# A change to a kernel

A Trainium2 kernel in Tile for eight cores. Each change is traced through the code before it is run; then its result is given, and at the end why.

## The inputs

From the reference program:

~~~python
kernel_name = 'mk_conv_preact_d2_conv_nchw64_d5a6e7'
~~~

The reference program's inputs, by name, type and shape, before any split over the cores:

~~~text
x: bfloat16 [8, 64, 256, 256]
L0_conv_w_LL: bfloat16 [64, 64]
L0_conv_b_LL: bfloat16 [64]
L0_conv_w_LH: bfloat16 [64, 64]
L0_conv_b_LH: bfloat16 [64]
L0_conv_w_HL: bfloat16 [64, 64]
L0_conv_b_HL: bfloat16 [64]
L0_conv_w_HH: bfloat16 [64, 64]
L0_conv_b_HH: bfloat16 [64]
L1_conv_weights1: bfloat16 [64, 64, 32, 32]
L1_conv_weights2: bfloat16 [64, 64, 32, 32]
~~~

## The kernel

This version passes the check below.

~~~python
import math
import ml_dtypes
import numpy as np
from concourse import bass, mybir
from concourse.libnrt import ArmIdentity
from concourse.kernels.custom_comms.operand import get_peer_info
_CORES = ("core_a", "core_b", "hbm")
_RANK_ARM = {a.logical: a for a in (ArmIdentity(k, n=128) for k in range(128))}
BF = mybir.dt.bfloat16
F32 = mybir.dt.float32
ALU = mybir.AluOpType
ACT = mybir.ActivationFunctionType
NB = 8
XR = 6
def input_shard_spec():
    return {
        "x": (None, None, _CORES, None),
        "L1_conv_weights1": (None, None, None, _CORES),
        "L1_conv_weights2": (None, None, None, _CORES),
    }
def _tables():
    n = np.arange(256)
    end = (n == 0) | (n == 255)
    eps_n = np.where(end, 1.0, 2.0)
    low = np.arange(32)
    kk = np.concatenate([low, 224 + low])
    eps_k = np.where((kk == 0) | (kk == 255), 1.0, 2.0)
    cos_l = np.cos(np.pi * n[:, None] * low[None, :] / 255.0)
    cos_k = np.cos(np.pi * n[:, None] * kk[None, :] / 255.0)
    dwf = eps_n[:, None] * cos_l
    dw = np.stack([dwf, dwf[n ^ 1]], 1).reshape(2, 128, 64).transpose(1, 0, 2)
    b01 = np.stack([dwf[0::2].sum(0), dwf[1::2].sum(0)])
    b3 = np.concatenate([-b01.sum(0, keepdims=True), b01]).reshape(3, 8, 4).transpose(0, 2, 1)
    b3 = np.repeat(b3[:, :, :, None], 16, 3).reshape(3, 512).astype(np.float32)
    dh = (eps_n[:, None] * cos_k).reshape(128, 2, 64)
    ck = (cos_k * eps_k[None, :]).T.reshape(2, 2, 16, 128, 2).transpose(1, 0, 2, 4, 3)
    cl = (cos_l * np.where(low == 0, 1.0, 2.0)[None, :]).T
    bf = ml_dtypes.bfloat16
    sgn = np.array([1.0, -1.0])
    mix = np.zeros((2, 64, 2, 2, 2, 64), np.float32)
    bc = np.zeros((4, 2, 3), np.float32)
    for s2 in range(2):
        for a in range(2):
            for eh in range(2):
                for ew in range(2):
                    mix[s2, :, a, eh, ew, :] = 0.25 * sgn[s2 * eh] * sgn[a * ew] * np.eye(64)
                    bc[2 * a + s2, eh, 1 + ew] = 0.5 * sgn[s2 * eh] * sgn[a * ew]
    w1 = np.zeros((128, 774), np.float32)
    w1[:, 0:512] = mix.reshape(128, 512)
    w1[:, 512:640] = np.eye(128)
    w1[:4, 640:646] = bc.reshape(4, 6)
    w2 = np.zeros((128, 640), np.float32)
    w1[:, 646:774] = dw.reshape(128, 128)
    w2[:, 0:128] = dh.reshape(128, 128)
    w2[:64, 128:384] = ck.reshape(64, 256)
    w2[:32, 384:640] = cl
    f = np.zeros((128, 132), np.float32)
    p = np.arange(128)
    f[:, 0:128] = ((p[:, None] % 64) // 2 == (p[None, :] % 64) // 2)
    for q in range(128):
        if q % 32 < 16:
            f[q, 128 + q % 2] = 1.0 / 32.0
            f[q, 130 + q % 2] = 1.0 / (32.0 * 4096.0)
    dc = np.zeros((8, 128, 1), np.float32)
    dc[0, :64, 0] = 510.0 * 510.0
    return w1.astype(bf), w2.astype(bf), f, dc, b3
def kernel(tc, ins, outs):
    nc = tc.nc
    out = outs[0]
    x = ins["x"]
    pid = nc.partition_id()
    t_w1, t_w2, t_f, t_dc, t_b3 = _tables()
    d_w1 = nc.inline_tensor(t_w1, name="tab_w1")
    d_w2 = nc.inline_tensor(t_w2, name="tab_w2")
    d_f = nc.inline_tensor(t_f, name="tab_f")
    d_b3 = nc.inline_tensor(t_b3, name="tab_b3")
    d_dc = nc.inline_tensor(t_dc, name="tab_dc")
    with (
        tc.tile_pool(name="cst", bufs=1) as cst,
        tc.tile_pool(name="wk", bufs=2) as wk,
        tc.tile_pool(name="one", bufs=1) as one,
        tc.tile_pool(name="pb", bufs=2, space=bass.MemoryType.PSUM) as pb,
        tc.tile_pool(name="ps", bufs=2, space=bass.MemoryType.PSUM) as ps,
    ):
        w1t = cst.tile([128, 774], BF, name="w1t")
        w2t = cst.tile([128, 640], BF, name="w2t")
        fc = cst.tile([128, 132], F32, name="fc")
        dcm = cst.tile([128, 1], F32, name="dcm")
        wl1 = cst.tile([128, 64, 128], BF, name="wl1")
        wm = cst.tile([128, 2, 128], F32, name="wm")
        wsum = cst.tile([128, 128], F32, name="wsum")
        bconst = cst.tile([128, 2], F32, name="bconst")
        wn = cst.tile([128, 2, 64], BF, name="wn")
        eps_t = cst.tile([128, 1], F32, name="eps_t")
        b4 = cst.tile([4, 64], BF, name="b4")
        csrc = cst.tile([1, 64], BF, name="csrc")
        cdst = cst.tile([8, NB, 64], BF, name="cdst")
        xb = [cst.tile([128, 16, 256], BF, name=f"xb{i}") for i in range(XR)]
        slots_d = cst.tile([128, 3, 4096], BF, name="slots_d")
        slots_x = [cst.tile([128, 4, 4096], BF, name=f"slots_x{i}") for i in range(2)]
        sg = [cst.tile([128, 2, 128], F32, name=f"sg{i}") for i in range(2)]
        yr = [cst.tile([128, 4, 2, 64], BF, name=f"yr{i}") for i in range(4)]
        b3 = cst.tile([3, 512], F32, name="b3")
        bc3 = cst.tile([3, 128], F32, name="bc3")
        mr3 = [cst.tile([128, 3], F32, name=f"mr3{i}") for i in range(2)]
        gall = [cst.tile([128, 16, 2, 64], BF, name=f"gall{i}") for i in range(3)]
        tz = [cst.tile([128, 64, 2, 2], BF, name=f"tz{i}") for i in range(2)]
        acc = [cst.tile([128, 2, 8], F32, name=f"acc{i}") for i in range(2)]
        mix = w1t[:, 0:512].rearrange("p (a e f) -> p a e f", a=2, e=2)
        idb = w1t[:, 512:640]
        bcf = w1t[0:4, 640:646].rearrange("p (h d) -> p h d", h=2)
        dw = w1t[:, 646:774].rearrange("p (c l) -> p c l", c=2)
        dh = w2t[:, 0:128].rearrange("p (d k) -> p d k", d=2)
        ck = w2t[0:64, 128:384].rearrange("p (d u) -> p d u", d=2)
        cl = w2t[:, 384:640]
        gm = fc[:, 0:128]
        wmode = wl1
        def load_x(b, n=1):
            t = xb[b % XR]
            s = 16 // n
            for j in range(n):
                for d in range(2):
                    nc.sync.dma_start(
                        out=t[64 * d : 64 * d + 64, s * j : s * j + s],
                        in_=x[b].rearrange("c (u d) w -> d c u w", d=2)[d][:, s * j : s * j + s],
                    )
        nc.gpsimd.memset(eps_t[:], 1e-5)
        warm = cst.tile([128, 1], F32, name="warm")
        nc.scalar.activation(out=warm[:], in_=eps_t[:], func=ACT.Sqrt)
        load_x(0, 2)
        for s, nm in enumerate("LL LH HL HH".split()):
            nc.gpsimd.dma_start(out=wn[64 * (s % 2) : 64 * (s % 2) + 64, s // 2], in_=ins["L0_conv_w_" + nm][:, :])
            nc.gpsimd.dma_start(out=b4[s : s + 1, :], in_=ins["L0_conv_b_" + nm][:].rearrange("(p o) -> p o", p=1))
        nc.gpsimd.dma_start(out=dcm[:], in_=d_dc[bass.ds(pid, 1), :, :].rearrange("r p o -> p (r o)"))
        nc.sync.dma_start(out=fc[:], in_=d_f[:, :])
        nc.sync.dma_start(out=w1t[:], in_=d_w1[:, :])
        nc.sync.dma_start(out=b3[:], in_=d_b3[:, :])
        load_x(1, 2)
        nc.sync.dma_start(out=w2t[:], in_=d_w2[:, :])
        def behind(ap):
            nc.sync.keepalive_nop([nc.sync.lower_ap(ap)])
        raw = [xb[XR - 2], xb[XR - 1]]
        prev = w2t[:]
        for o in range(2):
            for h, nm in enumerate(("L1_conv_weights1", "L1_conv_weights2")):
                behind(prev)
                prev = raw[o][64 * h : 64 * h + 64]
                nc.sync.dma_start(out=prev, in_=ins[nm][:, 32 * o : 32 * o + 32].rearrange("i o k l -> i o (k l)"))
        for b in range(2, XR - 2):
            for d in range(2):
                behind(prev)
                prev = xb[b][64 * d : 64 * d + 64]
                nc.sync.dma_start(out=prev, in_=x[b].rearrange("c (u d) w -> d c u w", d=2)[d])
        for i in range(2):
            nc.gpsimd.memset(tz[i][:], 0.0)
            nc.gpsimd.memset(acc[i][:], 0.0)
            nc.gpsimd.memset(mr3[i][:], 0.0)
        nc.gpsimd.memset(csrc[:], 0.0)
        for i in range(3):
            nc.vector.memset(gall[i][:], 0.0)
        recv = [t[:] for t in (slots_d, *slots_x, *sg, *yr, *gall, cdst)]
        with (
            tc.collective(replica_groups=[list(range(8))], shared_outs=recv, sems=10 * NB) as cc,
            tc.manual_schedule(engines={mybir.EngineType.PE, mybir.EngineType.DVE, mybir.EngineType.Activation, mybir.EngineType.Pool, mybir.EngineType.SP}),
        ):
            e1, e2, ey, e3, ec, ls, pd0, pd1, px0, px1 = (cc.sems[i * NB : (i + 1) * NB] for i in range(10))
            flight = []
            def stats_send(st, b, which, sem):
                pst = ps.tile([128, 512], F32, name="sm")
                nc.tensor.matmul(pst[0:2, 0:128], lhsT=st[:], rhs=gm, start=True, stop=True)
                so = wk.tile([2, 128], F32, name=f"so{which}")
                nc.vector.tensor_copy(out=so[:], in_=pst[0:2, 0:128])
                q = 32 * (b % 4)
                dst = sg[which][q : q + 16, b // 4, :]
                n = cc.remote_dma_broadcast_einops(dst, so[:], remote_sem=sem, repeat="R p f -> S (R p) f")
                cc.wait_inc(sem, n, acquire=[dst])
            def stats_recv(b, which):
                q = 32 * (b % 4)
                pst = ps.tile([128, 512], F32, name="sm")
                sel = fc[q : q + 16, 128 + 2 * which : 130 + 2 * which]
                nc.tensor.matmul(pst[:, 0:2], lhsT=sg[which][q : q + 16, b // 4, :], rhs=sel, start=True, stop=True)
                ms = wk.tile([128, 2], F32, name=f"ms{which}")
                nc.vector.tensor_copy(out=ms[:], in_=pst[:, 0:2])
                r = wk.tile([128, 1], F32, name=f"r{which}")
                nc.vector.scalar_tensor_tensor(out=r[:], in0=ms[:, 0:1], scalar=ms[:, 0:1], in1=ms[:, 1:2], op0=ALU.mult, op1=ALU.subtract)
                nc.vector.tensor_scalar(out=r[:], in0=r[:], scalar1=0.0, scalar2=None, op0=ALU.min)
                nc.scalar.activation(out=r[:], in_=r[:], func=ACT.Sqrt, bias=eps_t[:], scale=-1.0)
                nc.vector.reciprocal(out=r[:], in_=r[:])
                return ms, r
            def spectrum(b):
                t = xb[b % XR]
                sp = spec[b] = wk.tile([128, 2, 4, 8, 16], BF, name="spec", bufs=3)
                for uh in range(2):
                    xts = []
                    for wc in range(2):
                        xt = one.tile([128, 8, 128], BF, name="xt", bufs=4)
                        xts.append(xt)
                        pt = pb.tile([128, 8, 128], BF, name="pt")
                        for u in range(8):
                            nc.tensor.transpose(pt[:, u], t[:, 8 * uh + u, 128 * wc : 128 * wc + 128], idb)
                        if wc and b:
                            nc.vector.tensor_copy(out=xt[:], in_=pt[:])
                        else:
                            nc.scalar.copy(out=xt[:], in_=pt[:])
                        yield
                    pd_ = ps.tile([128, 512], F32, name="sm")
                    pv = pd_[:].rearrange("p (u f) -> p u f", u=8)
                    for u in range(8):
                        for wc in range(2):
                            nc.tensor.matmul(pv[:, u], lhsT=xts[wc][:, u, :], rhs=dw[:, wc], start=wc == 0, stop=wc == 1)
                    for i in range(2):
                        nc.scalar.copy(
                            out=sp[:, i, :, :, 8 * uh : 8 * uh + 8],
                            in_=pd_[:].rearrange("p (u t s j) -> p t j s u", u=8, t=2, s=8)[:, i])
                    yield
            def s1(b):
                t = xb[b % XR]
                st6 = wk.tile([128, 8, 6], F32, name="st6")
                for i in range(8):
                    nc.vector.bn_stats(out=st6[:, i, :], in_=t[:, 2 * i : 2 * i + 2, :].rearrange("p u w -> p (u w)"))
                    yield
                st = wk.tile([128, 2], F32, name="st1")
                nc.vector.bn_aggr(out=st[:], in_=st6[:].rearrange("p a b -> p (a b)"))
                nc.vector.scalar_tensor_tensor(out=st[:, 1:2], in0=st[:, 0:1], scalar=st[:, 0:1], in1=st[:, 1:2], op0=ALU.mult, op1=ALU.add)
                stats_send(st, b, 0, e1[b])
                yield
            def prep_weights():
                pst = ps.tile([128, 512], F32, name="sm")
                pw = pst[:, 0:256].rearrange("p (e h o) -> p e h o", e=2, h=2)
                for dy in range(2):
                    for eh in range(2):
                        for a in range(2):
                            nc.tensor.matmul(pw[64 * dy : 64 * dy + 64, :, eh ^ dy, :], lhsT=wn[:, a, :], rhs=mix[:, a, eh, :], start=a == 0, stop=a == 1)
                for h in range(2):
                    nc.tensor.matmul(pst[64 * h : 64 * h + 64, 256:258], lhsT=b4[:], rhs=bcf[:, h, 1:3], start=True, stop=True)
                    nc.tensor.matmul(pst[0:3, 384 + 64 * h : 448 + 64 * h], lhsT=bcf[:, h, :], rhs=b4[:], start=True, stop=True)
                nc.scalar.copy(out=wm[:].rearrange("p a b -> p (a b)"), in_=pst[:, 0:256])
                nc.scalar.copy(out=bconst[:], in_=pst[:, 256:258])
                nc.scalar.copy(out=bc3[:], in_=pst[0:3, 384:512])
                nc.gpsimd.tensor_tensor(out=wsum[:], in0=wm[:, 0], in1=wm[:, 1], op=ALU.add)
            def s2(b):
                t = xb[b % XR]
                ms, r = stats_recv(b, 0)
                yield
                a = wk.tile([128, 2, 128], BF, name="a")
                nc.vector.tensor_scalar(out=a[:], in0=wm[:], scalar1=r[:], scalar2=None, op0=ALU.mult)
                mr = mr3[b % 2]
                nc.vector.tensor_tensor(out=mr[:, 0:1], in0=ms[:, 0:1], in1=r[:], op=ALU.mult)
                pst = ps.tile([128, 512], F32, name="sm")
                nc.tensor.matmul(pst[:, 0:1], lhsT=wsum[:], rhs=mr[:, 0:1], start=True, stop=True)
                nc.tensor.matmul(pst[0:3, 128:256], lhsT=mr[:], rhs=wsum[:], start=True, stop=True)
                mwr = wk.tile([128, 1], F32, name="mwr")
                nc.vector.tensor_copy(out=mwr[:], in_=pst[:, 0:1])
                bias = wk.tile([128, 2], F32, name="bias")
                nc.vector.tensor_scalar(out=bias[:], in0=bconst[:], scalar1=mwr[:], scalar2=None, op0=ALU.subtract)
                row = wk.tile([3, 128], F32, name="row")
                nc.vector.tensor_tensor(out=row[:], in0=pst[0:3, 128:256], in1=bc3[:], op=ALU.add)
                ac = acc[b % 2]
                def group(g):
                    xv = t[:, 4 * g : 4 * g + 4, :].rearrange("p u (v d) -> p d u v", d=2)
                    bigs = [pb.tile([128, 512], F32, name="big", bufs=4) for _ in range(2)]
                    for dx in range(2):
                        for k in range(2):
                            nc.tensor.matmul(bigs[dx][:], lhsT=a[:, dx ^ k, :], rhs=xv[:, k], start=k == 0, stop=(k == 1 and dx == 0))
                        if dx:
                            nc.tensor.matmul(bigs[dx][:], lhsT=idb, rhs=xv[:, dx], start=False, stop=True)
                    for dx in range(2):
                        src = bigs[dx][:].rearrange("p (u v) -> p u v", u=4)
                        ao = ac[:, 0, 2 * g + dx : 2 * g + dx + 1]
                        if dx:
                            nc.scalar.activation(out=xv[:, dx], in_=src, func=ACT.Identity, bias=bias[:, dx : dx + 1], scale=1.0, accum_out=ao)
                        else:
                            nc.vector.scalar_tensor_tensor(out=xv[:, dx], in0=src, scalar=bias[:, dx : dx + 1], in1=xv[:, dx], op0=ALU.add, op1=ALU.add, accum_out=ao)
                def square(g):
                    junk = one.tile([128, 1024], BF, name="junk")
                    v = t[:, 4 * g : 4 * g + 4, :].rearrange("p u w -> p (u w)")
                    if b == 0 and g % 2:
                        nc.vector.scalar_tensor_tensor(out=junk[:], in0=v, scalar=1.0, in1=v, op0=ALU.mult, op1=ALU.mult, accum_out=ac[:, 1, g : g + 1])
                    else:
                        nc.scalar.activation(out=junk[:], in_=v, func=ACT.Square, accum_out=ac[:, 1, g : g + 1])
                yield
                group(0)
                yield
                group(1)
                square(0)
                yield
                sp = spec[b]
                py = ps.tile([128, 512], F32, name="sm")
                for j in range(4):
                    o = py[:, 128 * j : 128 * j + 128]
                    z0, z1 = (sp[:, i, j].rearrange("p s u -> p (s u)") for i in range(2))
                    nc.tensor.matmul(o, lhsT=z0, rhs=a[:, 0, :], start=True, stop=False)
                    nc.tensor.matmul(o, lhsT=z1, rhs=a[:, 1, :], start=False, stop=False)
                    nc.tensor.matmul(o, lhsT=z0, rhs=idb, start=False, stop=False)
                    nc.tensor.matmul(o, lhsT=b3[:, 128 * j : 128 * j + 128], rhs=row[:], start=False, stop=True)
                ys = wk.tile([128, 512], BF, name="ys")
                nc.vector.tensor_copy(out=ys[:], in_=py[:])
                n = cc.remote_dma_broadcast_einops(
                    yr[b % 4][:].rearrange("p j d o -> p (j d o)"), ys[:], remote_sem=ey[b],
                    rearrange="R (S u) f -> S (R u) f", sizes={"S": 8, "u": 16})
                cc.wait_inc(ey[b], n, acquire=[yr[b % 4][:]])
                square(1)
                yield
                group(2)
                yield
                group(3)
                square(2)
                yield
                square(3)
                st = wk.tile([128, 2], F32, name="st2")
                nc.vector.tensor_reduce(out=st[:], in_=ac[:], op=ALU.add, axis=mybir.AxisListType.X)
                stats_send(st, b, 1, e2[b])
                yield
            def s3(b):
                y = yr[b % 4]
                ms, r = stats_recv(b, 1)
                yield
                pst = ps.tile([128, 512], F32, name="sm")
                for l in range(4):
                    for h in range(2):
                        for d in range(2):
                            nc.tensor.matmul(
                                pst[64 * h : 64 * h + 64, 32 * l : 32 * l + 32],
                                lhsT=y[:, l, d, :], rhs=dh[:, d, 32 * h : 32 * h + 32],
                                start=d == 0, stop=d == 1)
                md = wk.tile([128, 1], F32, name="md")
                nc.vector.tensor_tensor(out=md[:], in0=ms[:, 0:1], in1=dcm[:], op=ALU.mult)
                z = tz[b % 2]
                zv = z[:].rearrange("p (k l) m h -> p k l m h", l=4)
                for h in range(2):
                    q = slice(64 * h, 64 * h + 64)
                    src = pst[q, 0:128].rearrange("p (l m k) -> p k l m", l=4, m=2)
                    nc.vector.tensor_scalar(out=zv[q, :, :, :, h], in0=src, scalar1=r[q], scalar2=None, op0=ALU.mult)
                nc.vector.tensor_scalar(out=z[0:64, 0, 0, 0:1], in0=pst[0:64, 0:1], scalar1=md[0:64], scalar2=r[0:64], op0=ALU.subtract, op1=ALU.mult)
                yield
                pf = ps.tile([128, 512], F32, name="sm")
                for m in range(64):
                    nc.tensor.matmul(pf[:, 4 * m : 4 * m + 4], lhsT=wmode[:, m, :], rhs=z[:, m].rearrange("p m h -> p (m h)"), start=True, stop=True)
                f = wk.tile([128, 4, 4, 16], BF, name="f")
                nc.vector.tensor_copy(out=f[:], in_=pf[:, 0:256].rearrange("p (k l j) -> p l j k", k=16, l=4))
                yield
                ptt = pb.tile([128, 8, 128], BF, name="pt")
                for l in range(4):
                    nc.tensor.transpose(ptt[0:64, l, :], f[:, l].rearrange("p j k -> p (j k)"), idb)
                ft = wk.tile([64, 4, 64], BF, name="ft")
                tv = ptt[:, 0:4, :].rearrange("p l (o m) -> p m l o", m=2)
                nc.vector.tensor_copy(out=ft[0:32], in_=tv[0:32, 0])
                nc.scalar.copy(out=ft[32:64], in_=tv[32:64, 1])
                yield
                pg = ps.tile([128, 512], F32, name="sm")
                gs = wk.tile([128, 2, 4, 64], BF, name="gs")
                for d in range(2):
                    nc.tensor.matmul(pg[:, 256 * d : 256 * d + 256], lhsT=ck[:, d, :], rhs=ft[:].rearrange("p l o -> p (l o)"), start=True, stop=True)
                nc.scalar.copy(out=gs[:, 0].rearrange("p l o -> p (l o)"), in_=pg[:, 0:256])
                nc.vector.tensor_copy(out=gs[:, 1].rearrange("p l o -> p (l o)"), in_=pg[:, 256:512])
                ga = gall[b % 3]
                if b:
                    nc.gpsimd.keepalive_nop([nc.gpsimd.lower_ap(gall[(b - 1) % 3][0:32])])
                if b >= 2:
                    nc.gpsimd.clobber_nop([nc.gpsimd.lower_ap(gall[(b + 1) % 3][0:32])])
                n = 0
                for d in range(2):
                    n += cc.remote_dma_broadcast_einops(
                        ga[0:32, :, d, :], gs[:, d], remote_sem=e3[b],
                        rearrange="R (S u) l o -> S (R l) u o", sizes={"S": 8, "u": 16})
                cc.wait_inc(e3[b], n, acquire=[ga[0:32]])
                yield
            def s4(b):
                t = xb[b % XR]
                ga = gall[b % 3]
                for g in range(4):
                    for h in range(2):
                        big = pb.tile([128, 2, 256], F32, name="big", bufs=4)
                        for i in range(2):
                            u = 4 * g + 2 * h + i
                            if h:
                                nc.tensor.matmul(big[:, i, :], lhsT=idb, rhs=t[:, u, :], start=True, stop=False)
                            nc.tensor.matmul(big[:, i, :], lhsT=ga[:, u].rearrange("p d o -> p (d o)"), rhs=cl, start=h == 0, stop=True)
                        dst = t[:, 4 * g + 2 * h : 4 * g + 2 * h + 2, :]
                        if h:
                            nc.scalar.copy(out=dst, in_=big[:])
                        else:
                            nc.vector.tensor_tensor(out=dst, in0=big[:], in1=dst, op=ALU.add)
                    yield
            def credit(b):
                nc.gpsimd.clobber_nop([nc.gpsimd.lower_ap(slots_d[:]), nc.gpsimd.lower_ap(slots_x[b % 2][:])])
                n = cc.remote_dma_broadcast_einops(cdst[:, b, :], csrc[:], remote_sem=ec[b], repeat="R p f -> S (R p) f")
                cc.wait_inc(ec[b], n, acquire=[cdst[:, b, :]])
                nc.gpsimd.clobber_nop([nc.gpsimd.lower_ap(cdst[:, b, :])])
            def write(b, src, r, u0, u1):
                us = 0.091 * (u1 - u0)
                for d in range(2):
                    ahead, k = 0.0, len(flight)
                    while k and ahead < 3.0:
                        k -= 1
                        ahead += flight[k][1]
                    if ahead >= 3.0 and k:
                        nc.sync.clobber_nop([nc.sync.lower_ap(flight[k - 1][0])])
                    dst = out[b].rearrange("o (r u d) w -> r d o u w", r=8, d=2)[r, d][:, u0:u1]
                    part = src[64 * d : 64 * d + 64]
                    flight.append((part, us))
                    nc.sync.dma_start(out=dst, in_=part, cond=pid == 0)
            def peer(base, r):
                return get_peer_info(_RANK_ARM[base + r].pa, _RANK_ARM[base].pa)
            def sent(b, r, base):
                cc.wait_inc(ls[b], 2 * peer(base, r).peer_dma_mask.bit_count(), acquire_for_writing=[xb[b % XR][:]], block_collective=True)
            def send(b, h):
                t = xb[b % XR]
                flat = t[:].rearrange("p u w -> p (u w)")
                sx = slots_x[b % 2]
                w = slice(2048 * h, 2048 * h + 2048)
                sd, px = (pd0, pd1)[h][b], (px0, px1)[h][b]
                for arm in tc.SwitchCoreId([mybir.EngineType.Pool], n=128):
                    r = arm.logical % 8
                    base = arm.logical - r
                    if r:
                        if h == 0 and b >= 2:
                            sent(b - 2, r, base)
                        p = peer(base, r)
                        dst, sem = (slots_d[:, r - 1, w], sd) if r < 4 else (sx[:, r - 4, w], px)
                        cc.remote_dma(dst, flat[:, w], remote_sem=sem, local_sem=ls[b], pid=p.peer_pid, routing_id=p.peer_routing_id, dma_engine_mask=p.peer_dma_mask)
                    else:
                        got = [sum(peer(base, q).peer_dma_mask.bit_count() for q in qs) for qs in (range(1, 4), range(4, 8))]
                        cc.wait_inc(sd, got[0], acquire=[slots_d[:, :, w]])
                        cc.wait_inc(px, got[1], acquire=[sx[:, :, w]])
            def writes(b):
                t = xb[b % XR]
                sx = slots_x[b % 2]
                def part(tile, i, h):
                    return tile[:, i, 2048 * h : 2048 * h + 2048].rearrange("p (u w) -> p u w", u=8)
                for h in range(2):
                    write(b, t[:, 8 * h : 8 * h + 8], 0, 8 * h, 8 * h + 8)
                for h in range(2):
                    for r in range(1, 4):
                        write(b, part(slots_d, r - 1, h), r, 8 * h, 8 * h + 8)
                    if b == 0:
                        for r in range(4, 8):
                            write(b, part(sx, r - 4, h), r, 8 * h, 8 * h + 8)
                if b:
                    for h in range(2):
                        for r in range(4, 8):
                            write(b, part(sx, r - 4, h), r, 8 * h, 8 * h + 8)
            spec = [None] * NB
            def spread():
                for o in range(2):
                    v = raw[o][:].rearrange("p u w -> p (u w)").rearrange("p (c q) -> p q c", q=64)
                    for i in range(8):
                        dst, src = wl1[:, 8 * i : 8 * i + 8, 64 * o : 64 * o + 64], v[:, 8 * i : 8 * i + 8]
                        if i % 2:
                            nc.scalar.copy(out=dst, in_=src)
                        else:
                            nc.gpsimd.tensor_copy(out=dst, in_=src)
                            yield
            def tail(b):
                if 2 <= b and b - 2 + XR < NB:
                    load_x(b - 2 + XR)
                writes(b)
            gens = {k: [f(b) for b in range(NB)] for k, f in (("bn", s1), ("sp", spectrum), ("s2", s2), ("s3", s3), ("s4", s4))}
            gens["sw"] = [spread()]
            def go(k, b, n=1):
                if b < len(gens[k]):
                    for _ in range(n):
                        next(gens[k][b], None)
            def slots(*rows):
                for row in rows:
                    for item in row:
                        if callable(item):
                            item()
                        else:
                            go(*item)
            go("bn", 0, 4)
            go("sp", 0, 2)
            go("bn", 0, 4)
            go("sp", 0, 3)
            go("bn", 0)
            prep_weights()
            go("sp", 0)
            slots(
                [("bn", 1), ("sp", 1)],
                [("bn", 1), ("sp", 1), ("sw", 0)],
                [("s2", 0), ("sw", 0)],
                [("s2", 0), ("sp", 1), ("sw", 0)],
                [("s2", 0), ("sw", 0)],
                [("s2", 0), ("bn", 1), ("sw", 0)],
                [("s2", 0), ("sp", 1)],
                [("s2", 0), ("bn", 1), ("sp", 1)],
                [("s2", 0), ("bn", 1), ("sw", 0)],
                [("s2", 0), ("bn", 1), ("sp", 1), ("sw", 0)],
                [("bn", 1, 3), ("sw", 0, 2)],
            )
            for b in range(XR - 2, XR):
                load_x(b)
            for b in range(NB):
                n = b + 1
                m = b + 2
                slots(
                    [("s2", n), ("sp", m), ("s3", b), ("bn", m)],
                    [("s3", b), ("s2", n), ("sp", m), ("bn", m)],
                    [("s3", b), ("s2", n), ("bn", m)],
                    [("s3", b), ("s2", n), ("sp", m), ("bn", m)],
                    [("s3", b), ("s2", n), ("bn", m)],
                    [("s2", n), ("sp", m), ("bn", m)],
                    [("s2", n), ("sp", m), ("bn", m)],
                    [("s4", b), ("bn", m, 2)],
                    [("s2", n), ("s4", b), (lambda: b and credit(b)), (lambda: send(b, 0)), ("sp", m)],
                    [("s4", b)],
                    [("s4", b), (lambda: send(b, 1)), (lambda: tail(b))],
                )
            for arm in tc.SwitchCoreId([mybir.EngineType.Pool], n=128):
                r = arm.logical % 8
                if r:
                    for b in range(NB - 2, NB):
                        sent(b, r, arm.logical - r)
~~~

## The check

Each version is built for the chip and then run in the instruction-level simulator with its race detector on. The run must end, and the outputs must be finite and agree with the reference within bounds. A version can fail by a data race, a semaphore race, a deadlock, NaN or inf, wrong values, a read of memory that it has not written, or a refusal by the build. The simulator fills memory that was never written with NaN and refuses most reads of bytes that still belong to an earlier tile. Tile gives a tile its slot at its first write; tiles of one tag take their slots in the order in which the code first writes them, while other ready work may be reordered; a deadlock over slots is found when the kernel is built.

## Change 1, to the kernel above

~~~diff
--- before.py
+++ after.py
@@ -29,51 +29,50 @@
     cos_k = np.cos(np.pi * n[:, None] * kk[None, :] / 255.0)
     dwf = eps_n[:, None] * cos_l
     dw = np.stack([dwf, dwf[n ^ 1]], 1).reshape(2, 128, 64).transpose(1, 0, 2)
-    b01 = np.stack([dwf[0::2].sum(0), dwf[1::2].sum(0)])
-    b3 = np.concatenate([-b01.sum(0, keepdims=True), b01]).reshape(3, 8, 4).transpose(0, 2, 1)
-    b3 = np.repeat(b3[:, :, :, None], 16, 3).reshape(3, 512).astype(np.float32)
     dh = (eps_n[:, None] * cos_k).reshape(128, 2, 64)
     ck = (cos_k * eps_k[None, :]).T.reshape(2, 2, 16, 128, 2).transpose(1, 0, 2, 4, 3)
     cl = (cos_l * np.where(low == 0, 1.0, 2.0)[None, :]).T
     bf = ml_dtypes.bfloat16
     sgn = np.array([1.0, -1.0])
     mix = np.zeros((2, 64, 2, 2, 2, 64), np.float32)
-    bc = np.zeros((4, 2, 3), np.float32)
+    bc = np.zeros((4, 2, 2), np.float32)
     for s2 in range(2):
         for a in range(2):
             for eh in range(2):
                 for ew in range(2):
                     mix[s2, :, a, eh, ew, :] = 0.25 * sgn[s2 * eh] * sgn[a * ew] * np.eye(64)
-                    bc[2 * a + s2, eh, 1 + ew] = 0.5 * sgn[s2 * eh] * sgn[a * ew]
+                    bc[2 * a + s2, eh, ew] = 0.5 * sgn[s2 * eh] * sgn[a * ew]
     w1 = np.zeros((128, 774), np.float32)
     w1[:, 0:512] = mix.reshape(128, 512)
     w1[:, 512:640] = np.eye(128)
-    w1[:4, 640:646] = bc.reshape(4, 6)
+    w1[:4, 640:644] = bc.reshape(4, 4)
     w2 = np.zeros((128, 640), np.float32)
     w1[:, 646:774] = dw.reshape(128, 128)
     w2[:, 0:128] = dh.reshape(128, 128)
     w2[:64, 128:384] = ck.reshape(64, 256)
     w2[:32, 384:640] = cl
-    f = np.zeros((128, 132), np.float32)
+    f = np.zeros((128, 260), np.float32)
     p = np.arange(128)
     f[:, 0:128] = ((p[:, None] % 64) // 2 == (p[None, :] % 64) // 2)
     for q in range(128):
         if q % 32 < 16:
             f[q, 128 + q % 2] = 1.0 / 32.0
             f[q, 130 + q % 2] = 1.0 / (32.0 * 4096.0)
-    dc = np.zeros((8, 128, 1), np.float32)
+    same = (p[:, None] % 64) == (p[None, :] % 64)
+    f[:, 132:260] = 255.0 * 255.0 * same * np.where((p[:, None] >= 64) & (p[None, :] >= 64), -1.0, 1.0)
+    dc = np.zeros((8, 128, 2), np.float32)
+    dc[0, :, 1] = 1.0
     dc[0, :64, 0] = 510.0 * 510.0
-    return w1.astype(bf), w2.astype(bf), f, dc, b3
+    return w1.astype(bf), w2.astype(bf), f, dc
 def kernel(tc, ins, outs):
     nc = tc.nc
     out = outs[0]
     x = ins["x"]
     pid = nc.partition_id()
-    t_w1, t_w2, t_f, t_dc, t_b3 = _tables()
+    t_w1, t_w2, t_f, t_dc = _tables()
     d_w1 = nc.inline_tensor(t_w1, name="tab_w1")
     d_w2 = nc.inline_tensor(t_w2, name="tab_w2")
     d_f = nc.inline_tensor(t_f, name="tab_f")
-    d_b3 = nc.inline_tensor(t_b3, name="tab_b3")
     d_dc = nc.inline_tensor(t_dc, name="tab_dc")
     with (
         tc.tile_pool(name="cst", bufs=1) as cst,
@@ -84,8 +83,8 @@
     ):
         w1t = cst.tile([128, 774], BF, name="w1t")
         w2t = cst.tile([128, 640], BF, name="w2t")
-        fc = cst.tile([128, 132], F32, name="fc")
-        dcm = cst.tile([128, 1], F32, name="dcm")
+        fc = cst.tile([128, 260], F32, name="fc")
+        dcm = cst.tile([128, 2], F32, name="dcm")
         wl1 = cst.tile([128, 64, 128], BF, name="wl1")
         wm = cst.tile([128, 2, 128], F32, name="wm")
         wsum = cst.tile([128, 128], F32, name="wsum")
@@ -98,17 +97,14 @@
         xb = [cst.tile([128, 16, 256], BF, name=f"xb{i}") for i in range(XR)]
         slots_d = cst.tile([128, 3, 4096], BF, name="slots_d")
         slots_x = [cst.tile([128, 4, 4096], BF, name=f"slots_x{i}") for i in range(2)]
-        sg = [cst.tile([128, 2, 128], F32, name=f"sg{i}") for i in range(2)]
+        sg = [cst.tile([16, 4, 128], F32, name=f"sg{i}") for i in range(2)]
         yr = [cst.tile([128, 4, 2, 64], BF, name=f"yr{i}") for i in range(4)]
-        b3 = cst.tile([3, 512], F32, name="b3")
-        bc3 = cst.tile([3, 128], F32, name="bc3")
-        mr3 = [cst.tile([128, 3], F32, name=f"mr3{i}") for i in range(2)]
         gall = [cst.tile([128, 16, 2, 64], BF, name=f"gall{i}") for i in range(3)]
         tz = [cst.tile([128, 64, 2, 2], BF, name=f"tz{i}") for i in range(2)]
         acc = [cst.tile([128, 2, 8], F32, name=f"acc{i}") for i in range(2)]
         mix = w1t[:, 0:512].rearrange("p (a e f) -> p a e f", a=2, e=2)
         idb = w1t[:, 512:640]
-        bcf = w1t[0:4, 640:646].rearrange("p (h d) -> p h d", h=2)
+        bcf = w1t[0:4, 640:644].rearrange("p (h d) -> p h d", h=2)
         dw = w1t[:, 646:774].rearrange("p (c l) -> p c l", c=2)
         dh = w2t[:, 0:128].rearrange("p (d k) -> p d k", d=2)
         ck = w2t[0:64, 128:384].rearrange("p (d u) -> p d u", d=2)
@@ -134,7 +130,6 @@
         nc.gpsimd.dma_start(out=dcm[:], in_=d_dc[bass.ds(pid, 1), :, :].rearrange("r p o -> p (r o)"))
         nc.sync.dma_start(out=fc[:], in_=d_f[:, :])
         nc.sync.dma_start(out=w1t[:], in_=d_w1[:, :])
-        nc.sync.dma_start(out=b3[:], in_=d_b3[:, :])
         load_x(1, 2)
         nc.sync.dma_start(out=w2t[:], in_=d_w2[:, :])
         def behind(ap):
@@ -154,7 +149,6 @@
         for i in range(2):
             nc.gpsimd.memset(tz[i][:], 0.0)
             nc.gpsimd.memset(acc[i][:], 0.0)
-            nc.gpsimd.memset(mr3[i][:], 0.0)
         nc.gpsimd.memset(csrc[:], 0.0)
         for i in range(3):
             nc.vector.memset(gall[i][:], 0.0)
@@ -170,23 +164,30 @@
                 nc.tensor.matmul(pst[0:2, 0:128], lhsT=st[:], rhs=gm, start=True, stop=True)
                 so = wk.tile([2, 128], F32, name=f"so{which}")
                 nc.vector.tensor_copy(out=so[:], in_=pst[0:2, 0:128])
-                q = 32 * (b % 4)
-                dst = sg[which][q : q + 16, b // 4, :]
+                dst = sg[which][:, b % 4, :]
                 n = cc.remote_dma_broadcast_einops(dst, so[:], remote_sem=sem, repeat="R p f -> S (R p) f")
                 cc.wait_inc(sem, n, acquire=[dst])
-            def stats_recv(b, which):
-                q = 32 * (b % 4)
+            def busy(dst, n):
+                for _ in range(n):
+                    nc.tensor.matmul(dst, lhsT=idb, rhs=w1t[:, 0:512], start=True, stop=True)
+            got = {}
+            def stats_recv(*what):
                 pst = ps.tile([128, 512], F32, name="sm")
-                sel = fc[q : q + 16, 128 + 2 * which : 130 + 2 * which]
-                nc.tensor.matmul(pst[:, 0:2], lhsT=sg[which][q : q + 16, b // 4, :], rhs=sel, start=True, stop=True)
-                ms = wk.tile([128, 2], F32, name=f"ms{which}")
-                nc.vector.tensor_copy(out=ms[:], in_=pst[:, 0:2])
-                r = wk.tile([128, 1], F32, name=f"r{which}")
-                nc.vector.scalar_tensor_tensor(out=r[:], in0=ms[:, 0:1], scalar=ms[:, 0:1], in1=ms[:, 1:2], op0=ALU.mult, op1=ALU.subtract)
-                nc.vector.tensor_scalar(out=r[:], in0=r[:], scalar1=0.0, scalar2=None, op0=ALU.min)
-                nc.scalar.activation(out=r[:], in_=r[:], func=ACT.Sqrt, bias=eps_t[:], scale=-1.0)
-                nc.vector.reciprocal(out=r[:], in_=r[:])
-                return ms, r
+                n = len(what)
+                ms = wk.tile([128, n, 2], F32, name=f"ms{n}", bufs=3)
+                r = wk.tile([128, n], F32, name=f"r{n}", bufs=3)
+                for i, (b, which) in enumerate(what):
+                    sel = fc[0:16, 128 + 2 * which : 130 + 2 * which]
+                    nc.tensor.matmul(pst[:, 2 * i : 2 * i + 2], lhsT=sg[which][:, b % 4, :], rhs=sel, start=True, stop=True)
+                    got[b, which] = (ms[:, i, 0:1], r[:, i : i + 1])
+                nc.vector.tensor_copy(out=ms[:].rearrange("p n s -> p (n s)"), in_=pst[:, 0 : 2 * n])
+                nc.vector.tensor_tensor(out=r[:], in0=ms[:, :, 0], in1=ms[:, :, 0], op=ALU.mult)
+                nc.vector.tensor_tensor(out=r[:], in0=r[:], in1=ms[:, :, 1], op=ALU.min)
+                nc.vector.tensor_tensor(out=r[:], in0=ms[:, :, 1], in1=r[:], op=ALU.subtract)
+                nc.scalar.activation(out=r[:], in_=r[:], func=ACT.Sqrt, bias=eps_t[:], scale=1.0)
+                def finish():
+                    nc.vector.reciprocal(out=r[:], in_=r[:])
+                return finish
             def spectrum(b):
                 t = xb[b % XR]
                 sp = spec[b] = wk.tile([128, 2, 4, 8, 16], BF, name="spec", bufs=3)
@@ -232,29 +233,24 @@
                         for a in range(2):
                             nc.tensor.matmul(pw[64 * dy : 64 * dy + 64, :, eh ^ dy, :], lhsT=wn[:, a, :], rhs=mix[:, a, eh, :], start=a == 0, stop=a == 1)
                 for h in range(2):
-                    nc.tensor.matmul(pst[64 * h : 64 * h + 64, 256:258], lhsT=b4[:], rhs=bcf[:, h, 1:3], start=True, stop=True)
-                    nc.tensor.matmul(pst[0:3, 384 + 64 * h : 448 + 64 * h], lhsT=bcf[:, h, :], rhs=b4[:], start=True, stop=True)
+                    nc.tensor.matmul(pst[64 * h : 64 * h + 64, 256:258], lhsT=b4[:], rhs=bcf[:, h, :], start=True, stop=True)
                 nc.scalar.copy(out=wm[:].rearrange("p a b -> p (a b)"), in_=pst[:, 0:256])
                 nc.scalar.copy(out=bconst[:], in_=pst[:, 256:258])
-                nc.scalar.copy(out=bc3[:], in_=pst[0:3, 384:512])
                 nc.gpsimd.tensor_tensor(out=wsum[:], in0=wm[:, 0], in1=wm[:, 1], op=ALU.add)
             def s2(b):
                 t = xb[b % XR]
-                ms, r = stats_recv(b, 0)
-                yield
+                mean, r = got[b, 0]
                 a = wk.tile([128, 2, 128], BF, name="a")
-                nc.vector.tensor_scalar(out=a[:], in0=wm[:], scalar1=r[:], scalar2=None, op0=ALU.mult)
-                mr = mr3[b % 2]
-                nc.vector.tensor_tensor(out=mr[:, 0:1], in0=ms[:, 0:1], in1=r[:], op=ALU.mult)
+                nc.vector.tensor_scalar(out=a[:], in0=wm[:], scalar1=r, scalar2=None, op0=ALU.mult)
+                mr = wk.tile([128, 1], F32, name="mr")
+                nc.vector.tensor_tensor(out=mr[:], in0=mean, in1=r, op=ALU.mult)
+                yield
                 pst = ps.tile([128, 512], F32, name="sm")
-                nc.tensor.matmul(pst[:, 0:1], lhsT=wsum[:], rhs=mr[:, 0:1], start=True, stop=True)
-                nc.tensor.matmul(pst[0:3, 128:256], lhsT=mr[:], rhs=wsum[:], start=True, stop=True)
+                nc.tensor.matmul(pst[:, 0:1], lhsT=wsum[:], rhs=mr[:], start=True, stop=True)
                 mwr = wk.tile([128, 1], F32, name="mwr")
                 nc.vector.tensor_copy(out=mwr[:], in_=pst[:, 0:1])
                 bias = wk.tile([128, 2], F32, name="bias")
                 nc.vector.tensor_scalar(out=bias[:], in0=bconst[:], scalar1=mwr[:], scalar2=None, op0=ALU.subtract)
-                row = wk.tile([3, 128], F32, name="row")
-                nc.vector.tensor_tensor(out=row[:], in0=pst[0:3, 128:256], in1=bc3[:], op=ALU.add)
                 ac = acc[b % 2]
                 def group(g):
                     xv = t[:, 4 * g : 4 * g + 4, :].rearrange("p u (v d) -> p d u v", d=2)
@@ -291,8 +287,7 @@
                     z0, z1 = (sp[:, i, j].rearrange("p s u -> p (s u)") for i in range(2))
                     nc.tensor.matmul(o, lhsT=z0, rhs=a[:, 0, :], start=True, stop=False)
                     nc.tensor.matmul(o, lhsT=z1, rhs=a[:, 1, :], start=False, stop=False)
-                    nc.tensor.matmul(o, lhsT=z0, rhs=idb, start=False, stop=False)
-                    nc.tensor.matmul(o, lhsT=b3[:, 128 * j : 128 * j + 128], rhs=row[:], start=False, stop=True)
+                    nc.tensor.matmul(o, lhsT=z0, rhs=idb, start=False, stop=True)
                 ys = wk.tile([128, 512], BF, name="ys")
                 nc.vector.tensor_copy(out=ys[:], in_=py[:])
                 n = cc.remote_dma_broadcast_einops(
@@ -302,6 +297,11 @@
                 square(1)
                 yield
                 group(2)
+                pst = ps.tile([128, 512], F32, name="sm")
+                for dx in range(2):
+                    nc.tensor.matmul(pst[:, 0:1], lhsT=fc[:, 132:260], rhs=bias[:, dx : dx + 1], start=dx == 0, stop=dx == 1)
+                corr[b] = wk.tile([128, 1], F32, name="corr", bufs=3)
+                nc.vector.tensor_scalar(out=corr[b][:], in0=pst[:, 0:1], scalar1=dcm[:, 1:2], scalar2=None, op0=ALU.mult)
                 yield
                 group(3)
                 square(2)
@@ -313,8 +313,7 @@
                 yield
             def s3(b):
                 y = yr[b % 4]
-                ms, r = stats_recv(b, 1)
-                yield
+                mean, r = got[b, 1]
                 pst = ps.tile([128, 512], F32, name="sm")
                 for l in range(4):
                     for h in range(2):
@@ -324,16 +323,19 @@
                                 lhsT=y[:, l, d, :], rhs=dh[:, d, 32 * h : 32 * h + 32],
                                 start=d == 0, stop=d == 1)
                 md = wk.tile([128, 1], F32, name="md")
-                nc.vector.tensor_tensor(out=md[:], in0=ms[:, 0:1], in1=dcm[:], op=ALU.mult)
+                nc.vector.scalar_tensor_tensor(out=md[:], in0=mean, scalar=dcm[:, 0:1], in1=corr[b][:], op0=ALU.mult, op1=ALU.subtract)
                 z = tz[b % 2]
                 zv = z[:].rearrange("p (k l) m h -> p k l m h", l=4)
                 for h in range(2):
                     q = slice(64 * h, 64 * h + 64)
                     src = pst[q, 0:128].rearrange("p (l m k) -> p k l m", l=4, m=2)
                     nc.vector.tensor_scalar(out=zv[q, :, :, :, h], in0=src, scalar1=r[q], scalar2=None, op0=ALU.mult)
-                nc.vector.tensor_scalar(out=z[0:64, 0, 0, 0:1], in0=pst[0:64, 0:1], scalar1=md[0:64], scalar2=r[0:64], op0=ALU.subtract, op1=ALU.mult)
+                for h, (m, mm, c) in enumerate(((0, 0, 0), (60, 1, 31))):
+                    q = slice(64 * h, 64 * h + 64)
+                    nc.vector.tensor_scalar(out=z[q, m, mm, h : h + 1], in0=pst[q, c : c + 1], scalar1=md[q], scalar2=r[q], op0=ALU.subtract, op1=ALU.mult)
                 yield
                 pf = ps.tile([128, 512], F32, name="sm")
+                busy(pf[:], 3)
                 for m in range(64):
                     nc.tensor.matmul(pf[:, 4 * m : 4 * m + 4], lhsT=wmode[:, m, :], rhs=z[:, m].rearrange("p m h -> p (m h)"), start=True, stop=True)
                 f = wk.tile([128, 4, 4, 16], BF, name="f")
@@ -348,6 +350,7 @@
                 nc.scalar.copy(out=ft[32:64], in_=tv[32:64, 1])
                 yield
                 pg = ps.tile([128, 512], F32, name="sm")
+                busy(pg[:], 2)
                 gs = wk.tile([128, 2, 4, 64], BF, name="gs")
                 for d in range(2):
                     nc.tensor.matmul(pg[:, 256 * d : 256 * d + 256], lhsT=ck[:, d, :], rhs=ft[:].rearrange("p l o -> p (l o)"), start=True, stop=True)
@@ -441,6 +444,7 @@
                         for r in range(4, 8):
                             write(b, part(sx, r - 4, h), r, 8 * h, 8 * h + 8)
             spec = [None] * NB
+            corr = [None] * NB
             def spread():
                 for o in range(2):
                     v = raw[o][:].rearrange("p u w -> p (u w)").rearrange("p (c q) -> p q c", q=64)
@@ -468,39 +472,39 @@
                             item()
                         else:
                             go(*item)
-            go("bn", 0, 4)
-            go("sp", 0, 2)
-            go("bn", 0, 4)
-            go("sp", 0, 3)
-            go("bn", 0)
+            fin = []
+            def get(*what):
+                def f():
+                    fin.append(stats_recv(*what))
+                return f
+            def done():
+                fin.pop()()
             prep_weights()
-            go("sp", 0)
             slots(
-                [("bn", 1), ("sp", 1)],
-                [("bn", 1), ("sp", 1), ("sw", 0)],
-                [("s2", 0), ("sw", 0)],
-                [("s2", 0), ("sp", 1), ("sw", 0)],
-                [("s2", 0), ("sw", 0)],
-                [("s2", 0), ("bn", 1), ("sw", 0)],
-                [("s2", 0), ("sp", 1)],
+                [("bn", 0, 4), ("sp", 0, 2), ("bn", 0, 5)],
+                [("sp", 0, 3), ("bn", 1, 2), get((0, 0)), done, ("s2", 0), ("sp", 0)],
+                [("sw", 0, 4), ("s2", 0), ("bn", 1)],
+                [("s2", 0), ("bn", 1)],
+                [("s2", 0), ("sw", 0), ("sp", 1)],
                 [("s2", 0), ("bn", 1), ("sp", 1)],
-                [("s2", 0), ("bn", 1), ("sw", 0)],
-                [("s2", 0), ("bn", 1), ("sp", 1), ("sw", 0)],
-                [("bn", 1, 3), ("sw", 0, 2)],
+                [("s2", 0), ("bn", 1), ("sp", 1)],
+                [("s2", 0), ("bn", 1, 2), ("sw", 0), ("sp", 1), ("bn", 1)],
+                [("s2", 0), ("sp", 1, 2), ("sw", 0, 3)],
             )
             for b in range(XR - 2, XR):
                 load_x(b)
             for b in range(NB):
                 n = b + 1
                 m = b + 2
+                both = get((b, 1), (n, 0)) if n < NB else get((b, 1))
                 slots(
-                    [("s2", n), ("sp", m), ("s3", b), ("bn", m)],
-                    [("s3", b), ("s2", n), ("sp", m), ("bn", m)],
-                    [("s3", b), ("s2", n), ("bn", m)],
-                    [("s3", b), ("s2", n), ("sp", m), ("bn", m)],
-                    [("s3", b), ("s2", n), ("bn", m)],
-                    [("s2", n), ("sp", m), ("bn", m)],
-                    [("s2", n), ("sp", m), ("bn", m)],
+                    [("sp", m), both, ("bn", m), done, ("s3", b), ("s2", n)],
+                    [("sp", m), ("bn", m), ("s2", n)],
+                    [("s3", b), ("bn", m), ("s2", n)],
+                    [("s3", b), ("sp", m), ("bn", m), ("s2", n)],
+                    [("s3", b), ("bn", m), ("s2", n)],
+                    [("sp", m), ("bn", m), ("s2", n)],
+                    [("sp", m), ("bn", m), ("s2", n)],
                     [("s4", b), ("bn", m, 2)],
                     [("s2", n), ("s4", b), (lambda: b and credit(b)), (lambda: send(b, 0)), ("sp", m)],
                     [("s4", b)],
~~~

### Trace

1. The hunks, in order.
 - `_tables`: `b3` goes; `bc` shrinks to `(4, 2, 2)` in columns 640:644; `f` grows to 260 columns, the last 128 a signed 255² matrix; `dc` becomes `(8, 128, 2)`.
 - Tiles: `fc` and `dcm` are wider, `sg` becomes `[16, 4, 128]` indexed `b % 4`, and `b3`, `bc3`, `mr3` go with their loads and memsets.
 - `stats_recv`: takes several (batch, which) pairs, fills `got`, and returns `finish`; tags `ms{n}` and `r{n}` have 3 bufs. `busy` adds PE writes.
 - `prep_weights`, `s2`: no `row`; a `corr[b]` is computed after `group(2)`.
 - `s3`: `md` uses `corr`; two modes are corrected; `busy` writes `pf` and `pg`.
 - Schedule: new prologue and loop rows, with `get` and `done`.

2. Is the bias contribution still complete? The old rank-3 term added b0(l)·(bias of even columns) + b1(l)·(bias of odd columns). With end weights 1 and interior weights 2, Σ eps·cos(πnl/255) is 510 at l=0 and 0 for other l below 32. The alternating sum is nonzero only at l=255. So b0 = b1 = 255 at l=0 and 0 elsewhere: only l=0 matters. Along rows the bias depends on parity, giving k=0: 255(even+odd), and k=255: 255(even−odd). Both lie in `kk` (0..31, 224..255). The two corrected modes are therefore all of them.

3. Does the matrix give these sums? As `lhsT`, `fc[i, 132+j]` sums over i with i%64 = j%64. For j<64 both signs are +; for j≥64 the term i≥64 is −. The two matmuls over `dx` accumulate both column biases, `start=dx == 0, stop=dx == 1`. The result is 255²·Σ on partitions 0..63 and 255²·(even−odd) on 64..127, since the partition is `64*d + c` with d the row parity. This agrees with step 2.

4. Which core owns l=0? `"p (u t s j) -> p t j s u"` makes l = 4s+j, and the send scatters s over S, so core 0 has l=0 at j=0. `dc[0, :, 1] = 1.0` masks `corr` to zero elsewhere. On the other cores `md` is 0, so both extra writes repeat `pst*r`.

5. Indices `(60, 1, 31)`: column 31 of l=0 is m=1, k=15 in `(l m k)`; z's `(k l)` is 15·4+0 = 60, `mm`=1, h=1. kk[63] is 255, which is h=1 column 31. Sign: `md = mean*dcm − corr`, and z = (pst − md)·r = (pst + corr − mean·510²)·r. For partitions ≥64 `dcm` column 0 is 0, and a constant mean has no k=255 component. The values hold, with only bf16 rounding moved.

6. Statistics: old r used −min(mean²−E2, 0); new r uses E2 − min(mean², E2), the same nonnegative variance, then sqrt(+1e-5). No NaN follows. `sel = fc[0:16, ...]` has 1/32 (for which=1, 1/(32·4096)) at q%2, matching the sixteen (R p) rows. Two `start=True` matmuls use disjoint columns; the later clears bits but no data, as the Trainium skill's PSUM page says, and nothing accumulates there.

7. Can a peer overwrite `sg` slot b%4 too early? Formerly the eight batches had eight places; now b and b+4 share one. For which=0, this core reads slot b in iteration b−1 (batch 0: prologue). A peer sends `e1[b+4]` in iteration b+2, row 7. Its PE earlier ran `both` in row 0 of that iteration, which needs `e2[b+2]` and `e1[b+3]` from this core. This core sent both in iteration b+1, through a PE matmul and DVE copy after the old read; the tensor engine page states matmuls start and complete in program order, and the old read's result was also copied by DVE before `so` was produced. With b=0: read in prologue, overwritten by `e1[4]` in iteration 2. For which=1: `e2[b]` read in iteration b, overwritten in iteration b+3, whose row 0 needs `e2[b+3]`, sent in iteration b+2. An ordered chain exists on every path, and semaphores remain distinct per batch.

8. Trip counts. `s1` needs 9: prologue batch 0 has 4+5; batch 1 has 2+1+1+1+1+2+1 = 9; the loop gives 7+2. `spectrum` needs 6: batch 0 2+3+1, batch 1 1+1+1+1+2, loop rows 0,1,3,5,6,8. `s2` has 8 segments: prologue rows 1..8; loop rows 0..6 and 8. `s3` has 4: rows 0,2,3,4. `spread` needs 9: 4+1+1+3. All finish, so `wl1` is complete before `load_x(4)` and `load_x(5)` reuse `raw`.

9. Are new names produced first? `got[0, 0]` comes before `s2(0)`; `got[b, 1]` and `got[n, 0]` come from `both`, before `done`, `s3`, `s2`. At b=7 only `(7, 1)` is fetched. `corr[b]` is written in segment 6 of `s2(b)`, an iteration before `s3(b)`. `e1[n]` is sent in row 7 and `e2[b]` in row 8 of the previous iteration (or prologue). `spec[b]` is complete before segment 5. `send` assigns its own local `got`, leaving the dictionary untouched.

10. Slots: `ms2` and `r2` are last read in row 0's `s3` and `s2`, well inside three bufs. `corr` lives about one iteration. Each "sm" tile is written and consumed before two further ones need its slot; none waits for a later writer. Banks: 2 "sm", 2 "pt", 4 "big" = 8, unchanged.

11. `busy`: bf16 `idb` and `w1t[:, 0:512]`, 512 fp32 outputs, exactly one bank, both operands loaded. The real matmuls into `pf` and `pg` start with `start=True`, so they overwrite. Same engine, issue order.

12. Operand legality: the correction's z writes have PSUM input, `md[q]` and `r[q]` on the same partitions 0 or 64. Strided `ms[:, :, 0]` reads are ordinary steps. `bcf` at 640:644 reshapes to `[4, 2, 2]`. Space: `sg` adds 2 KiB, `fc` 512 B, while `b3`, `bc3`, `row` release more than that.

13. Moved prologue: `prep_weights` depends only on loaded weights and tables. The four early `spread` steps wait on local loads already issued on SP, so no cross-core cycle arises.

14. Weighing: no fault was met. The riskiest new access is the remote write into the reused `sg` slot, closed by `both` waiting on `e2` and `e1` of later batches. A pass is forecast; the remaining doubt is numeric bounds and how the race detector sees that chain.

Verdict before the run: it passes the check (chance of passing: 88 in 100).

### Result

The version passed the check.

## Why change 1 passed

A near version read memory that it had not written, or went out of bounds:

~~~text
concourse.bass_interp.WorkerFailure: Worker process crashed during simulation: 1 (exit code 1), 2 (exit code 1), 3 (exit code 1), 4 (exit code 1), 5 (exit code 1), 6 (exit code 1), 7 (exit code 1), 8 (exit code 1)
Worker 1 raised RuntimeError: Attempt to read data for sbuf tensor sg1_139 (id: 29) accessed memory that's uninitialized
(The other workers' errors are in this exception's `raised`, and on stderr.)
~~~

From that version to this one:

~~~diff
--- before.py
+++ after.py
@@ -98,5 +98,5 @@
         slots_d = cst.tile([128, 3, 4096], BF, name="slots_d")
         slots_x = [cst.tile([128, 4, 4096], BF, name=f"slots_x{i}") for i in range(2)]
-        sg = [cst.tile([128, 2, 128], F32, name=f"sg{i}") for i in range(2)]
+        sg = [cst.tile([16, 4, 128], F32, name=f"sg{i}") for i in range(2)]
         yr = [cst.tile([128, 4, 2, 64], BF, name=f"yr{i}") for i in range(4)]
         gall = [cst.tile([128, 16, 2, 64], BF, name=f"gall{i}") for i in range(3)]
@@ -165,6 +165,5 @@
                 so = wk.tile([2, 128], F32, name=f"so{which}")
                 nc.vector.tensor_copy(out=so[:], in_=pst[0:2, 0:128])
-                q = 32 * (b % 4)
-                dst = sg[which][q : q + 16, b // 4, :]
+                dst = sg[which][:, b % 4, :]
                 n = cc.remote_dma_broadcast_einops(dst, so[:], remote_sem=sem, repeat="R p f -> S (R p) f")
                 cc.wait_inc(sem, n, acquire=[dst])
@@ -179,7 +178,6 @@
                 r = wk.tile([128, n], F32, name=f"r{n}", bufs=3)
                 for i, (b, which) in enumerate(what):
-                    q = 32 * (b % 4)
-                    sel = fc[q : q + 16, 128 + 2 * which : 130 + 2 * which]
-                    nc.tensor.matmul(pst[:, 2 * i : 2 * i + 2], lhsT=sg[which][q : q + 16, b // 4, :], rhs=sel, start=True, stop=True)
+                    sel = fc[0:16, 128 + 2 * which : 130 + 2 * which]
+                    nc.tensor.matmul(pst[:, 2 * i : 2 * i + 2], lhsT=sg[which][:, b % 4, :], rhs=sel, start=True, stop=True)
                     got[b, which] = (ms[:, i, 0:1], r[:, i : i + 1])
                 nc.vector.tensor_copy(out=ms[:].rearrange("p n s -> p (n s)"), in_=pst[:, 0 : 2 * n])
@@ -491,5 +489,5 @@
                 [("s2", 0), ("bn", 1), ("sp", 1)],
                 [("s2", 0), ("bn", 1), ("sp", 1)],
-                [("bn", 1, 2), ("sw", 0), ("sp", 1), ("bn", 1)],
+                [("s2", 0), ("bn", 1, 2), ("sw", 0), ("sp", 1), ("bn", 1)],
                 [("s2", 0), ("sp", 1, 2), ("sw", 0, 3)],
             )
@@ -507,5 +505,5 @@
                     [("s3", b), ("bn", m), ("s2", n)],
                     [("sp", m), ("bn", m), ("s2", n)],
-                    [("sp", m), ("bn", m)],
+                    [("sp", m), ("bn", m), ("s2", n)],
                     [("s4", b), ("bn", m, 2)],
                     [("s2", n), ("s4", b), (lambda: b and credit(b)), (lambda: send(b, 0)), ("sp", m)],
~~~

The change could most easily break in the hand-counted trips of `s2`. It has eight `yield`s, and the eighth segment holds `square(3)` and `stats_send(st, b, 1, e2[b])`, the only writer of `sg[1]`. Row 0 of the next iteration reads `sg[1]` through `both = get((b, 1), (n, 0))`, so all eight trips must come first.

Here the prologue gives batch 0 eight trips. The loop gives `s2(n)` one in each of rows 0 to 6 and one in row 8, also eight. The lines that make it so are `[("s2", 0), ("bn", 1, 2), ...]` and `[("sp", m), ("bn", m), ("s2", n)]` in row 6.

The near version lacks both entries and gives seven. Batch 0's last segment is then never issued, nothing is sent into `sg[1]`, no count on `e2[0]` is announced, and the first `both` reads unwritten bytes. The message names `sg1_139`. Only `stats_send(st, b, 1, e2[b])` writes that buffer, and with seven trips it is issued for no batch, so the missing send is the fault. The near version kept the earlier `sg` shape and matching indices, so the layout hunks do not explain it.

The deciding rule comes from the code's generator counts. A `wait_inc` declares a count and holds this core's later reads and writes of its `acquire=` buffers; `stats_send` declares it beside the send, so a segment that is never issued leaves the read with neither data nor a count to wait for.

On a chip. No chip run of this version is shown, and a pass in the simulator leaves that open.

The trace in hindsight. The forecast was right. Step 8 decided it: "`s2` has 8 segments: prologue rows 1..8; loop rows 0..6 and 8" recounts to eight trips each, and step 9 places the `e2[b]` send before its read. Step 14 ranked the reuse of `sg` slots as riskiest, while the near version's failure lay in the trip count that step 8 had closed. Step 7's chain recounts correctly: `e1[b+4]` goes out in iteration b+2, after `e2[b+2]` and `e1[b+3]` are received. The pass settles the doubts about numeric bounds and the detector's view of that chain, for the simulator only.

To carry over. Where a kernel is issued by generators advanced by hand, count each generator's `yield`s against its trips, prologue and loop separately, whenever segments or schedule rows move. Check that the segment holding a send is issued before the row that reads the sent buffer.
